# A change to a kernel

A Trainium2 kernel in raw Bass. Each change is traced through the code before it is run; then its result is given, and at the end why.

## The inputs

The reference program's inputs, by name, type and shape:

~~~text
x: float32 [1, 256, 512]
ctx_1024: float32 [1, 25088, 512]
L0_xattn_Wq: float32 [128, 512]
L0_xattn_bq: float32 [128]
L0_xattn_Wk: float32 [128, 512]
L0_xattn_bk: float32 [128]
L0_xattn_Wv: float32 [512, 512]
L0_xattn_bv: float32 [512]
L0_attn_W_kv_down: float32 [512, 128]
L0_attn_W_k_up: float32 [128, 512]
L0_attn_W_v_up: float32 [128, 512]
L0_attn_W_q: float32 [512, 512]
L0_attn_W_q_rope: float32 [512, 32]
L0_attn_W_k_rope: float32 [128, 32]
L0_attn_W_o: float32 [512, 512]
L0_ffn_gate_w: float32 [8, 512]
L0_ffn_wg: float32 [8, 512, 128]
L0_ffn_wu: float32 [8, 512, 128]
L0_ffn_wd: float32 [8, 128, 512]
~~~

## The kernel

This version passes the check below. Parts that the changes do not touch are left out, as marked.

~~~python
from contextlib import ExitStack
import concourse.bass as bass
from concourse import mybir
ALU = mybir.AluOpType
ACT = mybir.ActivationFunctionType
F32 = mybir.dt.float32
F32R = mybir.dt.float32r
BF16 = mybir.dt.bfloat16
U32 = mybir.dt.uint32
AX_X = mybir.AxisListType.X
P = 128
T = 256
D = 512
# ... lines 14 to 16 left out
HALF = (slice(0, TILE // 2), slice(TILE // 2, TILE))
# ... lines 18 to 20 left out
class Steps:
    def __init__(self, sem, names, inc=1):
        self.sem, self.names, self.inc, self.done = sem, list(names), inc, 0
        self.value = {n: inc * (i + 1) for i, n in enumerate(self.names)}
        assert len(self.value) == len(self.names)
    def of(self, name):
        return self.sem, self.value[name]
    def mark(self, name):
        assert self.names[self.done] == name, (self.names[self.done], name)
        self.done += 1
        return self.sem, self.inc
class Named:
    pass
def half(r):
    return slice(r * P, r * P + P)
def flat(t):
    return t.rearrange("p a b -> p (a b)")
def signals(nc, ctx, NB):
    def steps(name, names, inc=1):
        return Steps(ctx.enter_context(nc.semaphore("s_" + name)), names, inc)
    s = Named()
    tiles, last = range(NB), NB - 1
    halves = [(b, k) for b in tiles for k in range(2)]
    pairs = [(p, u) for p in range(NU) for u in range(2)]
    s.dx = [steps(f"dx{r}", ["x"], 16) for r in range(2)]
    s.dwk, s.did, s.dbk, s.dwq, s.dwq2, s.dwo = (steps(n, ["w"], 16) for n in ("dwk", "did", "dbk", "dwq", "dwq2", "dwo"))
    s.dt = [steps(f"dt{k}", [b for b in tiles if b != 1], 16) for k in range(2)]
    s.dtb = [steps(f"dt{k}b", [1], 16) for k in range(2)]
    s.dn0 = steps("dn0", tiles, 16)
    s.dn1 = steps("dn1", [b for b in tiles if b != 1], 16)
    s.dn1b = steps("dn1b", [1], 16)
    s.dlate = steps("dlate", range(10), 16)
    s.dup = steps("dup", range(10), 16)
    s.dwd = [steps(f"dwd{k}", [k, k + 2], 16) for k in range(2)]
    s.dout = steps("dout", range(3), 16)
    s.wz = steps("wz", ["wz"])
    s.pz = steps("pz", ["zacc", "one"])
    s.eps = steps("eps", ["eps"])
    s.sq0 = steps("sq0", ["sq"])
    s.wkh, s.wkl = steps("wkh", ["w"]), steps("wkl", ["w"])
    s.ln = steps("ln", [(n, "first", r) for r in range(2) for n in ("stats", "aggr")] + ["eps", "rec", "mul", "add", "inv"] +
                 [(n, m) for m in range(4) for n in ("stats", "aggr", "eps", "rec", "add", "inv")])
# ... lines 63 to 70 stand in the diff
    s.kp, s.kph, s.kpl = (steps(n, tiles) for n in ("kp", "kph", "kpl"))
    s.qp, s.qph, s.qpl = (steps(n, ["q"]) for n in ("qp", "qph", "qpl"))
    s.s, s.zf = steps("s", halves), steps("zf", halves)
    s.zh, s.zl, s.za = (steps(n, tiles) for n in ("zh", "zl", "za"))
# ... lines 75 to 86 stand in the diff
    s.hqh, s.hql, s.ck, s.ckv, s.qr, s.kr, s.k, s.v = (
        steps(n, range(2)) for n in ("hqh", "hql", "ck", "ckv", "qr", "kr", "k", "v"))
    s.ve_v, s.ve_a = steps("ve_v", [0]), steps("ve_a", [1])
    s.kaa = steps("kaa", [(0, 0), (0, 1), (0, 2), (1, 0), (1, 1)])
    s.kav = steps("kav", [(0, 3), (1, 2), (1, 3)])
    s.rt = steps("rt", [(r, k) for r in range(2) for k in range(3)])
    s.ro = [steps(f"ro{r}", [(w, u) for w in range(2) for u in range(2)], 16) for r in range(2)]
    s.q = steps("q", range(4))
    s.qaa = steps("qaa", [(0, 0), (0, 2), (1, 0), (1, 2), (3, 0), (3, 1), (3, 2)])
    s.qav = steps("qav", [(0, 1), (0, 3), (1, 1), (1, 3), (2, 0), (2, 1), (2, 2), (2, 3), (3, 3)])
    s.ss, s.mx, s.tr = (steps(n, pairs) for n in ("ss", "mx", "tr"))
    s.ex = steps("ex", [(p, u, c) for p, u in pairs for c in range(4 // (UNITS[p][0] + 1))])
    s.wta = steps("wta", [(2, 0), (3, 0), (4, 0), (4, 1), (5, 0), (5, 1)])
    s.wtv = steps("wtv", [(0, 0), (0, 1), (1, 0), (1, 1), (2, 1), (3, 1)])
    s.pv = steps("pv", [0, 2, 1, 3, 4, 5])
    s.rc = steps("rc", [("inv", 0), ("wide", 0), ("inv", 1), ("wide", 1)])
    s.rr, s.rrs, s.ae, s.al, s.wo = (steps(n, range(2)) for n in ("rr", "rr_s", "ae", "al", "wo"))
    s.ah = steps("ah", [0, (1, 0), (1, 1)])
    s.lneh, s.lnel, s.lg = (steps(n, range(2)) for n in ("lne_h", "lne_l", "lg"))
    s.gt = steps("gt", [(n, r) for r in range(2) for n in ("copy", "max", "index", "float", "hot", "wide")])
# ... lines 107 to 118 left out
def program(nc, x, ctxn, ctxt, wkt, wqt, wvt, bqk, bv, kvd, kup, vup, wq, qrope, krope, wo, gate, wg, wu, wd,
# ... lines 120 to 122 left out
    with ExitStack() as ctx:
# ... lines 124 to 133 left out
        def bank(i):
            return ps[i // 2][:, 512 * (i % 2):512 * (i % 2) + 512]
# ... lines 136 to 150 left out
        id_s = sb("id_s", [P, P])
        x_s = sb("x_s", [P, 2, D])
        h_s = sb("h_s", [P, 2, D])
        yTh = once("yTh", [P, 4, T], F32R)
        hT = sb("hT", [P, 4, T])
        yTl = once("yTl", [P, 4, T], F32R)
# ... lines 157 to 163 left out
        wvh = sb("wvh", [P, 4, D], F32R)
# ... lines 165 to 167 left out
        wvl = sb("wvl", [P, 4, D], F32R)
# ... lines 169 to 186 left out
        wql = sm("wql", [P, 4, D], F32R)
# ... lines 188 to 199 left out
        wqh = once("wqh", [P, 4, D], F32R)
        hTh = sb("hTh", [P, 4, T], F32R)
        hTl = sb("hTl", [P, 4, T], F32R)
        wo_s = once("wo_s", [P, 4, D])
        wol = sb("wol", [P, 4, D], F32R)
        woh = sb("woh", [P, 4, D], F32R)
# ... lines 206 to 217 left out
        qk = sa("qk", [P, 16, T])
        qa, ka = qk[:, 0:8], qk[:, 8:16]
# ... lines 220 to 222 left out
        rtx.close()
        wT = [sa(f"wT{i}", [P, 512]) for i in range(4)]
        att.close()
        gm = [sb(f"gm{i}", [P, 512]) for i in range(2)]
        g2 = [sb(f"g2{i}", [P, 512]) for i in range(2)]
        it = sb("it", [P, 8, P])
        itc = [sb(f"itc{i}", [P, P]) for i in range(2)]
        ixw = [sb(f"ixw{i}", [P, P]) for i in range(2)]
        tih = [sb(f"tih{i}", [P, P], F32R) for i in range(2)]
        til = [sb(f"til{i}", [P, P]) for i in range(2)]
        itl = [sb(f"itl{i}", [P, 8, P], F32R) for i in range(2)]
        itp = sb("itp", [P, 2, P])
        itn = sb("itn", [P, P])
        o_s = sb("o_s", [P, 2, D])
        sb("rest", [P, 512])
        wgh = sb("wgh", [P, 4, 8, P], F32R)
        wgl = sb("wgl", [P, 4, 8, P], F32R)
        wuh = sb("wuh", [P, 4, 8, P], F32R)
        wul = sb("wul", [P, 4, 8, P], F32R)
# ... lines 242 to 247 stand in the diff
        late = [(kvd_s[:], kvd), (qr_s[:], qrope), (kr_s[:], krope), (kup_s[:], kup), (vup_s[:], vup),
                (gate_s[:], gate), (cs_s[:], cossin), (mk_s[:], mask), (io_s[:], iota), (bv_s[:], bv)]
        ups = [tuple(flat(t[:, 2 * k:2 * k + 2]) for t in (wvt, wvh, wvl)) for k in range(2)]
        ups += [tuple(flat(t[:, c]) for t in m) for m in ((wg, wgh, wgl), (wu, wuh, wul)) for c in range(4)]
        mv = st[:, 12:16].rearrange("p (r k) -> p r k", r=2)
        SB, TB = ((4, 6), (5, 7)), (0, 3)
        UB, IB = ((5, 7), (4, 0)), (6, 3)
        AB = (1, 2, 5)
        IC = (bank(3)[:, 0:P], bank(2)[:, 0:P])
        SIDES = ((2, slice(0, T)), (5, slice(T, D)))
        def stat(k, n=2):
            return st[:, k:k + n]
        def col(m, k, n=1):
            return st[:, 32 * (m % 2) + k:32 * (m % 2) + k + n]
        def raw_t(b):
            return raw1 if b == 1 else rawt
        def raw_n(b, k):
            return wst if (b, k) == (1, 1) else rawn[:, HALF[k]]
        def t_landed(b, k):
# ... lines 267 to 274 left out
        def chunks(bk):
            return bank(bk).rearrange("p (c n) -> p c n", c=4)
# ... lines 277 to 282 left out
        def _(e):
# ... lines 284 to 302 left out
            e.wait_ge(*s.lnt.of(("first", 1)))
# ... lines 304 to 332 left out
            e.dma_start(wo_s[:], wo).then_inc(*s.dwo.mark("w"))
            wdp = [flat(wd[:, 2 * k:2 * k + 2, :]) for k in range(4)]
            e.wait_ge(*s.kp.of(last))
            e.dma_start(wds[0][:], wdp[0]).then_inc(*s.dwd[0].mark(0))
            e.wait_ge(*s.av1.of("y"))
            e.dma_start(wds[1][:], wdp[1]).then_inc(*s.dwd[1].mark(1))
            for r in range(2):
                n = half(r)
                e.wait_ge(*s.rt.of((r, 2)))
                for w, part in enumerate((qa, ka)):
                    a = rt[:, 2, w, n].rearrange("p (o n) -> p o n", o=1).to_broadcast([32, 8, P])
                    for u in range(2):
                        e.dma_start(part[64 * u + 32:64 * u + 64, :, n], a).then_inc(*s.ro[r].mark((w, u)))
            for k in range(2):
                e.wait_ge(*s.wdl.of(k))
                e.dma_start(wds[k][:], wdp[k + 2]).then_inc(*s.dwd[k].mark(k + 2))
            for i, (r, cols) in enumerate(((0, slice(0, D)), (1, SIDES[0][1]), (1, SIDES[1][1]))):
                e.wait_ge(*s.o.of(i))
                e.dma_start(outr[:, r, cols], o_s[:, r, cols]).then_inc(*s.dout.mark(i))
            e.wait_ge(*s.dout.of(2))
        @block.gpsimd
        def _(e):
# ... lines 355 to 360 stand in the diff
                return e.activation(dst, src, ACT.Copy, scale=scale)
            def table(fn, c=1):
                return e.activation(sq[0:1, c:c + 1], sq[0:1, 0:1], fn)
            def split_t(b, k):
                e.wait_ge(*t_landed(b, k).of(b))
                if b == 1:
                    e.wait_ge(*s.kw.of(k))
                    e.wait_ge(*s.tl.of((0, k)))
                copy(th[:, HALF[k]], raw_t(b)[:, HALF[k]]).then_inc(*s.th.mark((b, k)))
            def split_n(b, k):
                e.wait_ge(*n_landed(b, k).of(b))
                if k == 0 and b >= 2:
                    e.wait_ge(*s.av.of(b - 2))
                if k == 1 and 1 <= b < last:
                    e.wait_ge(*s.avh.of(b - 1))
                copy(n_part(nh, th, b, k), raw_n(b, k)).then_inc(*s.nh.mark((b, k)))
            def key_part(b):
                e.wait_ge(*s.kp.of(b))
                e.activation(kph[:], bank(b % 2), ACT.Identity, bias=bqk_s[:, 1:2]).then_inc(*s.kph.mark(b))
            def weights(b):
                for g in range(2):
# ... lines 382 to 385 left out
                    gs = slice(512 * g, 512 * g + 512)
                    e.activation(zf[:, gs], bank(2 + g), ACT.Sigmoid, scale=SC).then_inc(*s.zf.mark((b, g)))
                if b == 0:
                    e.wait_ge(*s.zf.of((0, 0)))
                    copy(zh[0][:, 0:512], zf[:, 0:512]).then_inc(*s.zh0.mark("zh"))
                e.wait_ge(*s.zf.of((b, 1)))
                if b == 0:
                    copy(zh[0][:, 512:1024], zf[:, 512:1024]).then_inc(*s.zh.mark(0))
                else:
                    copy(zh[b % 2][:], zf[:]).then_inc(*s.zh.mark(b))
            def query_weights(k):
# ... lines 397 to 400 left out
                n = slice(2 * k, 2 * k + 2)
                copy(flat(wqh[:, n]), flat(wq_s[:, n]), -0.125).then_inc(*s.wqh.mark(k))
            e.dma_start(wk_s[:], wkt).then_inc(*s.dwk.mark("w"))
            e.dma_start(id_s[:], ident).then_inc(*s.did.mark("w"))
# ... lines 405 to 408 left out
            copy(wkh[:], wk_s[:]).then_inc(*s.wkh.mark("w"))
            e.wait_ge(*s.ln.of(("aggr", "first", 1)))
            e.wait_ge(*s.eps.of("eps"))
            e.activation(stat(18), mv[:, :, 1], ACT.Sqrt, bias=eps_s[:]).then_inc(*s.lnq.mark("first"))
            split_t(0, 0)
            split_t(0, 1)
            e.wait_ge(*s.lnt.of(("first", 0)))
            copy(hT[:, :, 0:P], chunks(6), 2.0).then_inc(*s.lne_a.mark("first"))
# ... lines 417 to 424 left out
            for b in range(NB - 1):
# ... lines 426 to 439 left out
                if i is not None:
                    e.wait_ge(*s.dup.of(i))
                    copy(ups[i][1], wst).then_inc(*s.uph.mark(i))
            weights(last)
            def sum_turned(step, r, c, bk):
                e.wait_ge(*s.yt.of(step))
                copy(yTh[:, c, half(r)], chunks(bk)[:, c]).then_inc(*s.yt_e.mark(step))
            def output_weights(k):
                n = slice(2 * k, 2 * k + 2)
                copy(flat(woh[:, n]), flat(wo_s[:, n])).then_inc(*s.woh.mark(k))
            def root(m):
                e.wait_ge(*s.ln.of(("aggr", m)))
                e.activation(col(m, 14), col(m, 9), ACT.Sqrt, bias=eps_s[:]).then_inc(*s.lnq.mark(m))
            def key_copies(r, bk, part):
                src = bank(bk).rearrange("p (t n) -> p t n", t=4)
                for i in part:
                    copy(ka[64 * (i % 2):64 * (i % 2) + 32, i // 2::2, half(r)],
                         src[32 * i:32 * i + 32]).then_inc(*s.kaa.mark((r, i)))
            def value_copy(r, bk):
                e.wait_ge(*s.v.of(r))
                copy(v_s[:, r, :], bank(bk)).then_inc(*s.ve_a.mark(r))
            def latent(r, bk):
                e.wait_ge(*s.ck.of(r))
                copy(ckv[:, half(r)], bank(bk)[:, 0:P]).then_inc(*s.ckv.mark(r))
            def query_copies(t, bk, part=(0, 2)):
                e.wait_ge(*s.q.of(t))
                for i in part:
                    copy(qa[64 * (i % 2):64 * (i % 2) + 32, 2 * t + i // 2, :],
                         bank(bk)[32 * i:32 * i + 32, 0:T]).then_inc(*s.qaa.mark((t, i)))
            table(ACT.Sqrt)
            e.wait_ge(*s.av0.of("y"))
            copy(y_s[:, 0, :], bank(4)).then_inc(*s.ya.mark(0))
# ... lines 472 to 495 stand in the diff
            latent(1, 5)
            key_copies(0, 4, range(1, 3))
            table(ACT.Exp)
            query_copies(0, 1)
            query_copies(1, 5)
            e.wait_ge(*s.k.of(1))
            key_copies(1, 3, range(2))
            value_copy(1, 0)
            def exps(p):
                qt, heads = UNITS[p]
                n, cs = P * (qt + 1), 4 // (qt + 1)
                for u in range(2):
                    w, k = w_s[2 * (p % 2) + u], 2 * p + u
                    e.wait_ge(*s.mx.of((p, u)))
                    if p >= 2:
                        e.wait_ge(*s.tr.of((p - 2, u)))
                    for c in range(cs):
                        h = heads[u + 2 * c]
                        e.activation(w[:, n * c:n * c + n], sbank(p, u)[:, n * c:n * c + n], ACT.Exp,
                                     bias=sm_s[:, k, 4 + c:5 + c], scale=-1.0,
                                     accum_out=esum[:, qt, h:h + 1]).then_inc(*s.ex.mark((p, u, c)))
            def weights_out(p, u):
# ... lines 518 to 520 left out
                copy(wT[2 * (p % 2) + u][:], bank(TB[u])).then_inc(*s.wta.mark((p, u)))
# ... lines 522 to 528 left out
            copy(rr, bank(0)).then_inc(*s.rrs.mark(0))
# ... lines 530 to 535 left out
            root(2)
# ... lines 537 to 540 left out
            copy(rr, bank(4)).then_inc(*s.rrs.mark(1))
            def norm_high(r, bk):
                e.wait_ge(*s.lnt.of(2 + r))
                copy(hTh[:, :, half(r)], chunks(bk), 2.0).then_inc(*s.lneh.mark(r))
            def norm_full(r, bk):
                e.wait_ge(*s.lnel.of(r))
                copy(hT[:, :, half(r)], chunks(bk), 2.0).then_inc(*s.lne_a.mark(2 + r))
            def down_high(k):
                e.wait_ge(*s.dwd[k % 2].of(k))
                copy(flat(wdh[:, 2 * k:2 * k + 2]), wds[k % 2][:]).then_inc(*s.wdh.mark(k))
            def square(r, k):
                e.wait_ge(*s.gu.of((r, k, 0)))
                e.wait_ge(*s.gt.of(("hot", r)))
                for i in range(4):
                    x_ = 4 * k + i
                    m = e.activation(gm[k][:, half(i)], bank(UB[k][0])[:, half(i)], ACT.Relu, scale=oh[:, r, x_:x_ + 1])
# ... lines 557 to 561 left out
            def turned(r):
                e.wait_ge(*s.ti.of(r))
                copy(tih[r][:], bank(IB[r])[:, 0:P]).then_inc(*s.tih.mark(r))
            norm_high(0, 6)
            norm_full(0, 6)
            root(3)
# ... lines 568 to 581 left out
        def _(e):
            def split_t(b, k):
# ... lines 584 to 588 left out
                e.tensor_tensor(tl[:, n], raw_t(b)[:, n], th[:, n], ALU.subtract).then_inc(*s.tl.mark((b, k)))
            def split_n(b, k):
# ... lines 591 to 598 left out
                e.tensor_tensor(n_part(nl, tl, b, k), raw_n(b, k), n_part(nh, th, b, k),
                                ALU.subtract).then_inc(*s.nl.mark((b, k)))
            def key_part(b):
                e.wait_ge(*s.kph.of(b))
                e.scalar_tensor_tensor(out=kpl[:], in0=bank(b % 2), scalar=bqk_s[:, 1:2], in1=kph[:],
                                       op0=ALU.add, op1=ALU.subtract).then_inc(*s.kpl.mark(b))
            def weights(b):
                e.wait_ge(*s.zh.of(b))
                e.tensor_tensor(zl[b % 2][:], zf[:], zh[b % 2][:], ALU.subtract).then_inc(*s.zl.mark(b))
# ... lines 608 to 611 left out
            def query_weights(k):
                n = slice(2 * k, 2 * k + 2)
                e.wait_ge(*s.wqh.of(k))
                e.scalar_tensor_tensor(out=flat(wql[:, n]), in0=flat(wq_s[:, n]), scalar=-0.125, in1=flat(wqh[:, n]),
                                       op0=ALU.mult, op1=ALU.subtract).then_inc(*s.wql.mark(k))
            e.memset(eps_s[:], EPS).then_inc(*s.eps.mark("eps"))
            e.memset(sq[:], 1.0).then_inc(*s.sq0.mark("sq"))
            for r in range(2):
                e.wait_ge(*s.dx[r].of("x"))
                e.bn_stats(st[:, 6 * r:6 * r + 6], x_s[:, r, :]).then_inc(*s.ln.mark(("stats", "first", r)))
                e.wait_ge(*s.ln.of(("stats", "first", r)))
                e.bn_aggr(mv[:, r, :], st[:, 6 * r:6 * r + 6]).then_inc(*s.ln.mark(("aggr", "first", r)))
            e.wait_ge(*s.ln.of(("aggr", "first", 1)))
            e.tensor_scalar(stat(16), mv[:, :, 1], EPS, None, ALU.add).then_inc(*s.ln.mark("eps"))
            e.wait_ge(*s.lnq.of("first"))
            e.reciprocal(stat(20), stat(18)).then_inc(*s.ln.mark("rec"))
            e.wait_ge(*s.ln.of("rec"))
            e.tensor_tensor(stat(22), stat(16), stat(20), ALU.mult).then_inc(*s.ln.mark("mul"))
# ... lines 630 to 634 left out
            for r in range(2):
                e.tensor_scalar(h_s[:, r, :], x_s[:, r, :], mv[:, r, 0:1], stat(26 + r, 1),
                                ALU.subtract, ALU.mult).then_inc(*s.lnh.mark(("first", r)))
            e.wait_ge(*s.wkh.of("w"))
            e.tensor_tensor(wkl[:], wk_s[:], wkh[:], ALU.subtract).then_inc(*s.wkl.mark("w"))
            split_t(0, 0)
            e.wait_ge(*s.lnt.of(("first", 1)))
            e.tensor_scalar(hT[:, :, P:T], chunks(7), 2.0, None, ALU.mult).then_inc(*s.lne_v.mark("first"))
# ... lines 643 to 645 left out
            e.scalar_tensor_tensor(out=qpl[:], in0=bank(6)[:, 0:T], scalar=bqk_s[:, 0:1], in1=qph[:],
                                   op0=ALU.add, op1=ALU.subtract).then_inc(*s.qpl.mark("q"))
            key_part(0)
            split_t(1, 1)
            split_n(0, 0)
            for b in range(NB - 1):
                weights(b)
                if b == 0:
                    split_n(0, 1)
                weight_sum(b)
                key_part(b + 1)
                if b + 2 < NB:
                    split_t(b + 2, 0)
                    split_t(b + 2, 1)
                split_n(b + 1, 0)
                split_n(b + 1, 1)
                if b >= NB - 3:
                    query_weights(b - (NB - 3))
                i = up_turn(b)
                if i is not None:
                    e.wait_ge(*s.uph.of(i))
                    e.tensor_tensor(ups[i][2], wst, ups[i][1], ALU.subtract).then_inc(*s.upl.mark(i))
            weights(last)
            weight_sum(last)
# ... lines 670 to 686 stand in the diff
                e.tensor_tensor(flat(wol[:, n]), flat(wo_s[:, n]), flat(woh[:, n]), ALU.subtract).then_inc(*s.wol.mark(k))
            def norm_stats(m, bk):
                r = m % 2
                e.tensor_tensor(x1[:, r, :], bank(bk), x1[:, r, :], ALU.add).then_inc(*s.x1.mark(m))
                e.wait_ge(*s.x1.of(m))
                e.bn_stats(col(m, 0, 6), x1[:, r, :]).then_inc(*s.ln.mark(("stats", m)))
                e.wait_ge(*s.ln.of(("stats", m)))
                e.bn_aggr(col(m, 8, 2), col(m, 0, 6)).then_inc(*s.ln.mark(("aggr", m)))
                e.wait_ge(*s.ln.of(("aggr", m)))
                e.tensor_scalar(col(m, 12), col(m, 9), EPS, None, ALU.add).then_inc(*s.ln.mark(("eps", m)))
            def norm_rows(m):
                r = m % 2
                e.wait_ge(*s.lnq.of(m))
                e.reciprocal(col(m, 16), col(m, 14)).then_inc(*s.ln.mark(("rec", m)))
                e.wait_ge(*s.ln.of(("rec", m)))
                e.scalar_tensor_tensor(out=col(m, 18), in0=col(m, 12), scalar=col(m, 16), in1=col(m, 14),
                                       op0=ALU.mult, op1=ALU.add).then_inc(*s.ln.mark(("add", m)))
                e.wait_ge(*s.ln.of(("add", m)))
                e.reciprocal(col(m, 20), col(m, 18)).then_inc(*s.ln.mark(("inv", m)))
                e.wait_ge(*s.ln.of(("inv", m)))
                e.tensor_scalar(h_s[:, r, :], x1[:, r, :], col(m, 8), col(m, 20),
                                ALU.subtract, ALU.mult).then_inc(*s.lnh.mark(m))
            def query_low(r):
                e.wait_ge(*s.hqh.of(r))
                e.tensor_tensor(hql[:, :, half(r)], hT[:, :, half(r)], hqh[:, :, half(r)],
                                ALU.subtract).then_inc(*s.hql.mark(r))
            def rope(r, bk):
                n = half(r)
# ... lines 715 to 717 left out
                for k in range(2):
                    a = bank(bk)[32 * k:32 * k + 32, 0:T].rearrange("p (w n) -> p w n", w=2)
                    e.tensor_tensor(rt[:, k, :, n], a, cs2[32 * k:32 * k + 32, :, n],
                                    ALU.mult).then_inc(*s.rt.mark((r, k)))
                e.wait_ge(*s.rt.of((r, 1)))
                e.tensor_tensor(rt[:, 2, :, n], rt[:, 0, :, n], rt[:, 1, :, n], ALU.add).then_inc(*s.rt.mark((r, 2)))
            def key_copies(r, bk, part):
                e.wait_ge(*s.k.of(r))
                src = bank(bk).rearrange("p (t n) -> p t n", t=4)
                for i in part:
                    e.tensor_copy(ka[64 * (i % 2):64 * (i % 2) + 32, i // 2::2, half(r)],
                                  src[32 * i:32 * i + 32]).then_inc(*s.kav.mark((r, i)))
            def value_copy(r, bk):
                e.wait_ge(*s.v.of(r))
                e.tensor_copy(v_s[:, r, :], bank(bk)).then_inc(*s.ve_v.mark(r))
            def query_copies(t, bk, part=(1, 3)):
                e.wait_ge(*s.q.of(t))
                for i in part:
                    e.tensor_copy(qa[64 * (i % 2):64 * (i % 2) + 32, 2 * t + i // 2, :],
                                  bank(bk)[32 * i:32 * i + 32, 0:T]).then_inc(*s.qav.mark((t, i)))
            sum_turned(0)
            e.wait_ge(*s.zs1.of("z"))
            e.tensor_copy(zcol[:], bank(0)[:, 0:2]).then_inc(*s.zr.mark("z"))
            e.wait_ge(*s.zr.of("z"))
            e.wait_ge(*s.dlate.of(9))
            for r in range(2):
                e.scalar_tensor_tensor(out=x_s[:, r, :], in0=bv_s[:], scalar=zcol[:, r:r + 1], in1=x_s[:, r, :],
                                       op0=ALU.mult, op1=ALU.add).then_inc(*s.xb.mark(r))
            output_weights(0)
            e.wait_ge(*s.xp.of(0))
# ... lines 748 to 764 stand in the diff
            value_copy(0, 6)
            query_copies(0, 1)
            query_copies(1, 5)
            key_copies(1, 3, range(2, 4))
            def maxima(p):
                c = 4 // (UNITS[p][0] + 1)
                for u in range(2):
                    e.wait_ge(*s.ss.of((p, u)))
                    e.tensor_reduce(sm_s[:, 2 * p + u, 4:4 + c], sbank(p, u).rearrange("p (c n) -> p c n", c=c),
                                    AX_X, ALU.min).then_inc(*s.mx.mark((p, u)))
            def weights_out(p, u):
                e.wait_ge(*s.tr.of((p, u)))
                if p >= 2:
                    e.wait_ge(*s.pv.of(p - 2))
                e.tensor_copy(wT[2 * (p % 2) + u][:], bank(TB[u])).then_inc(*s.wtv.mark((p, u)))
            def sums(qt):
                p = max(p for p in range(NU) if UNITS[p][0] == qt)
                e.wait_ge(*s.ex.of((p, 1, 3 if qt == 0 else 1)))
                e.reciprocal(einv[:, qt, :], esum[:, qt, :]).then_inc(*s.rc.mark(("inv", qt)))
# ... lines 784 to 786 left out
            src = [chunks(bk) for bk in AB]
            parts = (slice(0, 3), slice(3, 4))
            r4 = rr[:].rearrange("p (t n) -> p t n", t=4)
            def out_high(qt):
                e.wait_ge(*s.rrs.of(qt))
                if qt == 0:
                    e.wait_ge(*s.pv.of(2))
                    e.tensor_tensor(aTh[:, :, half(0)], src[0], r4, ALU.mult).then_inc(*s.ah.mark(0))
                else:
                    for w, c in enumerate(parts):
                        e.wait_ge(*s.pv.of(4 + w))
                        e.tensor_tensor(aTh[:, c, half(1)], src[1 + w][:, c], r4[:, c], ALU.mult).then_inc(*s.ah.mark((1, w)))
            def out_low(qt):
                n = half(qt)
                if qt:
                    e.tensor_tensor(aT[:, parts[0], n], src[1][:, parts[0]], r4[:, parts[0]], ALU.mult)
                    e.tensor_tensor(aT[:, parts[1], n], src[2][:, parts[1]], r4[:, parts[1]], ALU.mult).then_inc(*s.ae.mark(1))
                else:
                    e.tensor_tensor(aT[:, :, n], src[0], r4, ALU.mult).then_inc(*s.ae.mark(0))
                e.wait_ge(*s.ae.of(qt))
                e.tensor_tensor(aTl[:, :, n], aT[:, :, n], aTh[:, :, n], ALU.subtract).then_inc(*s.al.mark(qt))
# ... lines 808 to 830 left out
            def norm_low(r, bk):
                n = half(r)
                e.wait_ge(*s.lneh.of(r))
                e.scalar_tensor_tensor(out=hTl[:, :, n], in0=chunks(bk), scalar=2.0, in1=hTh[:, :, n],
                                       op0=ALU.mult, op1=ALU.subtract).then_inc(*s.lnel.mark(r))
            def down_low(k):
                n = slice(2 * k, 2 * k + 2)
                e.wait_ge(*s.wdh.of(k))
                e.tensor_tensor(flat(wdl[:, n]), wds[k % 2][:], flat(wdh[:, n]), ALU.subtract).then_inc(*s.wdl.mark(k))
            def route(r, bk):
                e.wait_ge(*s.lg.of(r))
                e.tensor_copy(lg[:, r, :], bank(bk)[:, 0:8]).then_inc(*s.gt.mark(("copy", r)))
                e.wait_ge(*s.gt.of(("copy", r)))
# ... lines 844 to 851 left out
            def inter(r, k):
# ... lines 853 to 856 left out
                e.tensor_tensor(flat(it[:, 4 * k:4 * k + 4]), bank(UB[k][1]), g2[k][:], ALU.mult).then_inc(*s.it.mark((r, k)))
# ... lines 858 to 874 left out
            def turned(r):
                e.wait_ge(*s.tih.of(r))
                e.tensor_tensor(til[r][:], bank(IB[r])[:, 0:P], tih[r][:], ALU.subtract).then_inc(*s.til.mark(r))
            def dealt(r, g):
                w = slice(2 * g, 2 * g + 2)
# ... lines 880 to 882 left out
                for o, a, step in ((ith, tih, s.ith), (itl, til, s.itl)):
                    a = a[r][:].rearrange("p (o n) -> p o n", o=1).to_broadcast([P, 2, P])
                    e.tensor_tensor(o[r][:, w, :], hot[r][:, w, :], a, ALU.mult).then_inc(*step.mark((r, g)))
# ... lines 886 to 915 left out
            result(0, 0, 0, bank(1), slice(0, D))
# ... lines 917 to 919 left out
            for i, (b, cols) in enumerate(SIDES):
                result(1 + i, 1, (1, i), bank(b)[:, 0:T], cols)
        @block.tensor
        def _(e):
            def mm(o, w, x, start, stop):
                return e.matmul(o, w, x, start=start, stop=stop)
            KEYS = [(wkh, th), (wkl, th), (wkh, tl)]
            def key(b, i, c):
                w, t = KEYS[i]
                return mm(bank(b % 2), w[:, c * P:(c + 1) * P], t[:, c * 512:(c + 1) * 512],
# ... lines 930 to 937 left out
            def score(b, i, j):
                k, w = [(kph, qph), (kph, qpl), (kpl, qph)][i]
                return mm(bank(2 + j // 2)[:, T * (j % 2):T * (j % 2) + T], k[:, j * P:(j + 1) * P], w[:],
# ... lines 941 to 951 left out
            def value(b, j, r, i):
                z, parts, spare = [(zh, nh, th), (zl, nh, th), (zh, nl, tl)][i]
                n = n_part(parts, spare, b, j // 2)[:, (j % 2) * D:(j % 2) * D + D]
                return mm(bank(4 + r), z[b % 2][:, j * T + r * P:j * T + r * P + P], n,
# ... lines 956 to 1005 left out
            def transposes(src, r, bk):
                for k in range(4):
                    m = e.transpose(bank(bk)[:, k * P:(k + 1) * P], src[:, r, k * P:(k + 1) * P], id_s[:])
                return m
            e.wait_ge(*s.wz.of("wz"))
            for _ in range(17):
                mm(bank(7), wz[:, 0:P], wz[:], True, True)
            e.wait_ge(*s.did.of("w"))
            for r in range(2):
                e.wait_ge(*s.lnh.of(("first", r)))
                transposes(h_s, r, 6 + r).then_inc(*s.lnt.mark(("first", r)))
# ... lines 1017 to 1029 left out
            e.wait_ge(*s.lne_a.of("first"))
            e.wait_ge(*s.lne_v.of("first"))
            e.wait_ge(*s.dwq.of("w"))
            for c in range(4):
                m = mm(bank(6)[:, 0:T], wq0[:, c * P:(c + 1) * P], hT[:, c, :], c == 0, c == 3)
# ... lines 1035 to 1049 left out
                        m.then_inc(*s.s.mark((0, j // 2)))
            e.wait_ge(*s.th.of((1, 1)))
            for i, c in ((0, 2), (0, 3), (1, 2), (1, 3)):
                key(1, i, c)
            e.wait_ge(*s.tl.of((1, 0)))
            key(1, 2, 0)
            key(1, 2, 1)
            e.wait_ge(*s.tl.of((1, 1)))
            key(1, 2, 2)
            key(1, 2, 3).then_inc(*s.kp.mark(1))
            values(0)
            for b in range(1, NB - 1):
                scores(b)
                keys(b + 1)
                if b < NB - 2:
                    values(b)
            row_values(last - 1, 0, (2, 3), True)
            scores(last)
            row_values(last - 1, 1, (2,), False)
            last_values(0).then_inc(*s.av0.mark("y"))
# ... lines 1070 to 1082 stand in the diff
                return m
            def latents(r, b_c, b_q):
                n = half(r)
                project(bank(b_c)[:, 0:P], kvd_s, n).then_inc(*s.ck.mark(r))
                e.wait_ge(*s.x1.of(r))
                project(bank(b_q)[:, 0:P], qr_s, n).then_inc(*s.qr.mark(r))
                e.wait_ge(*s.ckv.of(r))
                mm(bank(b_q)[:, P:T], kr_s[:], ckv[:, n], True, True).then_inc(*s.kr.mark(r))
            def keys_up(r, b_k):
                n = half(r)
                for t in range(4):
                    m = mm(bank(b_k)[:, P * t:P * t + P], kup_s[:, P * t:P * t + P], ckv[:, n], t == 0, t == 3)
                m.then_inc(*s.k.mark(r))
            def values_up(r, b_v, k):
                w = slice(T * k, T * k + T)
                return mm(bank(b_v)[:, w], ckv[:, half(r)], vup_s[:, w], k == 0, k == 1)
            def query(t, bk):
                n = half(t)
                for i, (w, h) in enumerate(((wqh, hqh), (wql, hqh), (wqh, hql))):
                    if t == 0:
                        for step in ((s.hqh, s.wqh), (s.wql,), (s.hql,))[i]:
                            e.wait_ge(*step.of(1))
                    for c in range(4):
                        m = mm(bank(bk)[:, 0:T], w[:, c, n], h[:, c, :], (i, c) == (0, 0), (i, c) == (2, 3))
                m.then_inc(*s.q.mark(t))
            e.wait_ge(*s.ya.of(0))
            transposes(y_s, 0, 6).then_inc(*s.yt.mark(0))
            value(last, 0, 1, 2)
            value(last, 0, 1, 1)
            e.wait_ge(*s.zs.of("z"))
            e.wait_ge(*s.pz.of("one"))
            for r in range(2):
                m = mm(bank(0)[:, r:r + 1], zsum[:, half(r)], one_s[:], True, True)
            m.then_inc(*s.zs1.mark("z"))
# ... lines 1117 to 1140 stand in the diff
            e.wait_ge(*s.lnh.of(1))
            for k in range(4):
# ... lines 1143 to 1150 stand in the diff
            keys_up(1, 3)
            values_up(1, 0, 0)
            values_up(1, 0, 1).then_inc(*s.v.mark(1))
            def head_scores(p):
                qt, heads = UNITS[p]
                n = P * (qt + 1)
                for i, h in enumerate(heads):
                    u, k = h % 2, i // 2
                    rows = slice(64 * u, 64 * u + 64)
                    mm(sbank(p, u)[:, n * k:n * k + n], qa[rows, h // 2, half(qt)], ka[rows, h // 2, 0:n],
                       i < 2, False)
                c = 512 // n
                for u in range(2):
                    o = sbank(p, u).rearrange("p (c n) -> p c n", c=c)[:, :, n - P:n]
                    mm(o, mk_s[:, 1, :], mk_s[:, 0:1, :].to_broadcast([P, c, P]), False, True).then_inc(*s.ss.mark((p, u)))
            def weights_turn(p):
                for u in range(2):
                    e.wait_ge(*s.ex.of((p, u, 4 // (UNITS[p][0] + 1) - 1)))
                    if p:
                        e.wait_ge(*weights_t(p - 1, u))
                    for c in range(4):
                        m = e.transpose(bank(TB[u])[:, c * P:c * P + P], w_s[2 * (p % 2) + u][:, c * P:c * P + P], id_s[:])
                    m.then_inc(*s.tr.mark((p, u)))
            def head_values(p):
                qt, heads = UNITS[p]
                for kt in range(qt + 1):
                    for i, h in enumerate(heads):
# ... lines 1178 to 1180 left out
                        m = mm(bank(o)[d:d + 32, t * P:t * P + P], v_s[:, kt, 32 * h:32 * h + 32],
# ... lines 1182 to 1184 left out
            def sums_spread(qt, bk):
                e.wait_ge(*s.rc.of(("wide", qt)))
                for t in range(4):
                    m = e.transpose(bank(bk)[:, P * t:P * t + P], eexp[:, 4 * t:4 * t + 4, :].rearrange("p h o -> p (h o)"),
                                    id_s[:])
                m.then_inc(*s.rr.mark(qt))
            def project_o(r, bk):
                n = half(r)
                e.wait_ge(*s.ah.of((1, 0) if r else 0))
                for i, (t, w) in enumerate(((aTh, woh), (aTh, wol), (aTl, woh))):
                    if i == 2:
                        e.wait_ge(*s.al.of(r))
                    for c in range(4):
                        if r and (i, c) == (0, 3):
                            e.wait_ge(*s.ah.of((1, 1)))
                        m = mm(bank(bk), t[:, c, n], w[:, c, :], (i, c) == (0, 0), (i, c) == (2, 3))
# ... lines 1201 to 1212 left out
            e.wait_ge(*s.kaa.of((1, 1)))
            e.wait_ge(*s.kav.of((1, 3)))
            head_scores(1)
            e.wait_ge(*s.ve_a.of(1))
            weights_turn(0)
            e.wait_ge(*s.qaa.of((3, 2)))
            e.wait_ge(*s.qav.of((3, 3)))
            head_scores(2)
            weights_turn(1)
            head_values(0)
            head_scores(3)
            weights_turn(2)
            head_scores(4)
            e.wait_ge(*weights_t(2, 0))
            sums_spread(0, 0)
            e.wait_ge(*weights_t(2, 1))
            head_values(2)
            head_values(1)
            e.wait_ge(*s.ex.of((3, 1, 1)))
# ... lines 1232 to 1238 stand in the diff
            head_values(3)
            weights_turn(5)
            sums_spread(1, 4)
            head_values(4)
            e.wait_ge(*weights_t(5, 1))
            head_values(5)
            def logits(r, bk):
                e.wait_ge(*s.lne_a.of(2 + r))
                for c in range(4):
                    m = mm(bank(bk)[:, 0:8], hT[:, c, half(r)], gate_s[:, c, :], c == 0, c == 3)
                m.then_inc(*s.lg.mark(r))
            def turn_index(r):
                e.wait_ge(*s.gt.of(("wide", r)))
                e.transpose(IC[r], ixw[r][:], id_s[:]).then_inc(*s.tx.mark(r))
            def turn(r):
                e.wait_ge(*s.fold.of((r, 1)))
                e.transpose(bank(IB[r])[:, 0:P], itc[r][:], id_s[:]).then_inc(*s.ti.mark(r))
            def experts_up(r, k, j):
                wh, wl = ((wgh, wgl), (wuh, wul))[j]
                n = 0
                for c in range(4):
                    for w, h in ((wh, hTh), (wl, hTh), (wh, hTl)):
                        n += 1
                        m = mm(bank(UB[k][j]), h[:, c, half(r)], flat(w[:, c, 4 * k:4 * k + 4, :]), n == 1, n == 12)
                m.then_inc(*s.gu.mark((r, k, j)))
            def down(r, o, experts, cols, wait_weights=False):
                for x_ in experts:
# ... lines 1266 to 1270 left out
                    for j, (t, w) in enumerate(((ith, wdh), (ith, wdl), (itl, wdh))):
                        m = mm(o, t[r][:, x_, :], w[:, x_, cols], (x_, j) == (experts[0], 0) and not (r == 0 and x_),
# ... lines 1273 to 1276 left out
            transposes(h_s, 0, 6).then_inc(*s.lnt.mark(2))
# ... lines 1278 to 1286 left out
            transposes(h_s, 1, 2).then_inc(*s.lnt.mark(3))
# ... lines 1288 to 1303 left out
            down(0, bank(1), range(4), slice(0, D), True)
            turn(1)
            down(0, bank(1), range(4, 8), slice(0, D), True).then_inc(*s.wd.mark(0))
            down(1, bank(7), range(6), slice(0, D)).then_inc(*s.wd.mark((1, "wide")))
            for i, (b, cols) in enumerate(SIDES):
# ... lines 1309 to 1363 left out
~~~

## The check

Each version is built for the chip and then run in the instruction-level simulator with its race detector on. The run must end, and the outputs must be finite and agree with the reference within bounds. A version can fail by a data race, a semaphore race, a deadlock, NaN or inf, wrong values, a read of memory that it has not written, or a refusal by the build. The simulator fills memory that was never written with NaN and refuses most reads of bytes that still belong to an earlier tile.

## Change 1, to the kernel above

~~~diff
--- before.py
+++ after.py
@@ -63,8 +63,8 @@
     s.lnq = steps("lnq", ["first", 0, 1, 2, 3])
     s.lnh = steps("lnh", [("first", 0), ("first", 1), 0, 1, 2, 3])
     s.lnt = steps("lnt", [("first", 0), ("first", 1), 0, (1, 0), (1, 1), (1, 2), (1, 3), 2, 3])
-    s.lne_a = steps("lne_a", ["first", 1, 2, 3])
-    s.lne_v = steps("lne_v", ["first", 0, 1])
+    s.lne_a = steps("lne_a", ["first", 0, (1, 0), (1, 1), 2, 3])
+    s.lne_v = steps("lne_v", ["first", 0])
     s.th, s.tl, s.nh, s.nl = (steps(n, halves) for n in ("th", "tl", "nh", "nl"))
     s.kw = steps("kw", range(2))
     s.kl = steps("kl", ["kl"])
@@ -75,12 +75,15 @@
     s.zh0 = steps("zh0", ["zh"])
     s.av, s.avh = (steps(n, range(NB - 2)) for n in ("av", "avh"))
     s.uph, s.upl = (steps(n, range(10)) for n in ("uph", "upl"))
-    s.wqh, s.wql, s.woh, s.wol = (steps(n, range(2)) for n in ("wqh", "wql", "woh", "wol"))
+    s.wqh, s.wql, s.woh = (steps(n, range(2)) for n in ("wqh", "wql", "woh"))
+    s.wol, s.wol_p = steps("wol", [0]), steps("wol_p", [1])
     s.zs, s.zs1, s.zr = (steps(n, ["z"]) for n in ("zs", "zs1", "zr"))
     s.xb = steps("xb", range(2))
     s.av0, s.av1 = steps("av0", ["y"]), steps("av1", ["y"])
     s.ya = steps("ya", [0, (1, 0), (1, 1)])
-    s.yt, s.yt_e, s.yt_l = (steps(n, [0, (1, 0), (1, 1)]) for n in ("yt", "yt_e", "yt_l"))
+    s.yt, s.yt_e = (steps(n, [0, (1, 0), (1, 1)]) for n in ("yt", "yt_e"))
+    s.yt_l, s.yt_p = steps("yt_l", [0]), steps("yt_p", [(1, 0), (1, 1)])
+    s.yt_f = steps("yt_f", [(1, 0), (1, 1)])
     s.xp = steps("xp", range(2))
     s.x1 = steps("x1", range(4))
     s.cs = steps("cs", range(2))
@@ -242,6 +245,7 @@
         wq0 = zf
         wst = flat(h_s[:])
         x1, y_s = x_s, h_s
+        yTf = qk[:, 0:2, :].rearrange("p a (b n) -> p (a b) n", b=2)
         xr = x.rearrange("a (r p) d -> p (a r) d", p=P)
         outr = out.rearrange("a (r p) d -> p (a r) d", p=P)
         ctn = ctxn.rearrange("(b p j) d -> b p (j d)", p=P, j=4)
@@ -355,6 +359,15 @@
             e.memset(wz[:], 0.0).then_inc(*s.wz.mark("wz"))
             e.memset(zacc[:], 0.0).then_inc(*s.pz.mark("zacc"))
             e.memset(one_s[:], 1.0).then_inc(*s.pz.mark("one"))
+            for w in range(2):
+                c = slice(2 * w, 2 * w + 2)
+                e.wait_ge(*s.yt_f.of((1, w)))
+                e.wait_ge(*s.yt_e.of((1, w)))
+                e.tensor_tensor(yTl[:, c, half(1)], yTf[:, c], yTh[:, c, half(1)],
+                                ALU.subtract).then_inc(*s.yt_p.mark((1, w)))
+            e.wait_ge(*s.woh.of(1))
+            n = slice(2, 4)
+            e.tensor_tensor(flat(wol[:, n]), flat(wo_s[:, n]), flat(woh[:, n]), ALU.subtract).then_inc(*s.wol_p.mark(1))
         @block.scalar
         def _(e):
             def copy(dst, src, scale=1.0):
@@ -472,24 +485,31 @@
             sum_turned(0, 0, slice(0, 4), 6)
             e.wait_ge(*s.dwo.of("w"))
             output_weights(0)
-            root(0)
             e.wait_ge(*s.av1.of("y"))
             for w, cols in enumerate((slice(0, T), slice(T, D))):
                 copy(y_s[:, 1, cols], bank(5)[:, cols]).then_inc(*s.ya.mark((1, w)))
             for w in range(2):
                 sum_turned((1, w), 1, slice(2 * w, 2 * w + 2), (7, 4)[w])
-            output_weights(1)
+            for w in range(2):
+                c = slice(2 * w, 2 * w + 2)
+                copy(yTf[:, c], chunks((7, 4)[w])[:, c]).then_inc(*s.yt_f.mark((1, w)))
+            root(0)
             e.wait_ge(*s.dlate.of(9))
             for w, f in enumerate((-0.125, 1.0)):
                 copy(cs2[:, w, :], cs_s[:], f).then_inc(*s.cs.mark(w))
+            output_weights(1)
+            e.wait_ge(*s.lnt.of(0))
+            copy(hT[:, 2:4, half(0)], chunks(4)[:, 2:4], 2.0).then_inc(*s.lne_a.mark(0))
             e.wait_ge(*s.lne_v.of(0))
+            e.wait_ge(*s.lne_a.of(0))
             copy(hqh[:, :, half(0)], hT[:, :, half(0)]).then_inc(*s.hqh.mark(0))
             latent(0, 1)
             root(1)
-            e.wait_ge(*s.lnt.of((1, 3)))
-            copy(hT[:, 2:4, half(1)], chunks(7)[:, 2:4], 2.0).then_inc(*s.lne_a.mark(1))
-            e.wait_ge(*s.lne_v.of(1))
-            e.wait_ge(*s.lne_a.of(1))
+            for w in range(2):
+                c = slice(2 * w, 2 * w + 2)
+                e.wait_ge(*s.lnt.of((1, 2 * w + 1)))
+                copy(hT[:, c, half(1)], chunks((0, 7)[w])[:, c], 2.0).then_inc(*s.lne_a.mark((1, w)))
+            e.wait_ge(*s.lne_a.of((1, 1)))
             copy(hqh[:, :, half(1)], hT[:, :, half(1)]).then_inc(*s.hqh.mark(1))
             e.wait_ge(*s.k.of(0))
             key_copies(0, 4, range(1))
@@ -670,17 +690,9 @@
             e.wait_ge(*s.za.of(last))
             e.tensor_reduce(zsum[:], zacc[:].rearrange("p (j n) -> p n j", j=4), AX_X, ALU.add).then_inc(*s.zs.mark("z"))
             def sum_turned(r):
-                if r == 0:
-                    e.wait_ge(*s.yt_e.of(0))
-                    e.wait_ge(*s.zs.of("z"))
-                    e.tensor_tensor(yTl[:, :, half(r)], chunks(6), yTh[:, :, half(r)],
-                                    ALU.subtract).then_inc(*s.yt_l.mark(0))
-                else:
-                    for w in range(2):
-                        c = slice(2 * w, 2 * w + 2)
-                        e.wait_ge(*s.yt_e.of((1, w)))
-                        e.tensor_tensor(yTl[:, c, half(r)], chunks((7, 4)[w])[:, c], yTh[:, c, half(r)],
-                                        ALU.subtract).then_inc(*s.yt_l.mark((1, w)))
+                e.wait_ge(*s.yt_e.of(r))
+                e.wait_ge(*s.zs.of("z"))
+                e.tensor_tensor(yTl[:, :, half(r)], chunks(6), yTh[:, :, half(r)], ALU.subtract).then_inc(*s.yt_l.mark(r))
             def output_weights(k):
                 n = slice(2 * k, 2 * k + 2)
                 e.wait_ge(*s.woh.of(k))
@@ -748,17 +760,13 @@
             e.wait_ge(*s.xb.of(1))
             norm_stats(0, 2)
             norm_rows(0)
-            sum_turned(1)
             e.wait_ge(*s.lnt.of(0))
-            e.tensor_scalar(hT[:, :, half(0)], chunks(0), 2.0, None, ALU.mult).then_inc(*s.lne_v.mark(0))
-            output_weights(1)
-            query_low(0)
+            e.tensor_scalar(hT[:, 0:2, half(0)], chunks(0)[:, 0:2], 2.0, None, ALU.mult).then_inc(*s.lne_v.mark(0))
             e.wait_ge(*s.xp.of(1))
             norm_stats(1, 3)
             norm_rows(1)
-            e.wait_ge(*s.lnt.of((1, 1)))
-            e.tensor_scalar(hT[:, 0:2, half(1)], chunks(0)[:, 0:2], 2.0, None, ALU.mult).then_inc(*s.lne_v.mark(1))
             rope(0, 2)
+            query_low(0)
             query_low(1)
             key_copies(0, 4, range(3, 4))
             rope(1, 7)
@@ -1070,13 +1078,17 @@
             for i in range(3):
                 value(last - 1, 3, 1, i)
             value(last, 0, 1, 0)
-            def project_v(r, bk):
-                for i, (t, w) in enumerate(((yTh, wvh), (yTh, wvl), (yTl, wvh))):
-                    for c in range(4):
-                        if i != 1 and c % 2 == 0:
-                            e.wait_ge(*(s.yt_l if i else s.yt_e).of((1, c // 2) if r else 0))
-                        m = mm(bank(bk), t[:, c, half(r)], w[:, c, :], (i, c) == (0, 0), (i, c) == (2, 3))
-                m.then_inc(*s.xp.mark(r))
+            def project_v(r, bk, part):
+                for n in part:
+                    i, c = n // 4, n % 4
+                    t, w = ((yTh, wvh), (yTh, wvl), (yTl, wvh))[i]
+                    if i == 0 and c % 2 == 0:
+                        e.wait_ge(*s.yt_e.of((1, c // 2) if r else 0))
+                    if i == 2 and c % 2 == 0:
+                        e.wait_ge(*(s.yt_p.of((1, c // 2)) if r else s.yt_l.of(0)))
+                    m = mm(bank(bk), t[:, c, half(r)], w[:, c, :], n == 0, n == 11)
+                if n == 11:
+                    m.then_inc(*s.xp.mark(r))
             def project(o, w, n):
                 for c in range(4):
                     m = mm(o, w[:, c, :], hT[:, c, n], c == 0, c == 3)
@@ -1117,24 +1129,29 @@
             e.wait_ge(*s.upl.of(1))
             e.wait_ge(*s.zf.of((last, 1)))
             value(last, 1, 1, 0)
-            project_v(0, 2)
+            project_v(0, 2, range(8))
             value(last, 1, 1, 1)
             value(last, 1, 1, 2)
             for j in (2, 3):
                 for i in range(3):
                     m = value(last, j, 1, i)
             m.then_inc(*s.av1.mark("y"))
+            project_v(0, 2, range(8, 12))
             for k in range(4):
                 if k % 2 == 0:
                     e.wait_ge(*s.ya.of((1, k // 2)))
                 m = e.transpose(bank(7 if k < 2 else 4)[:, k * P:(k + 1) * P], y_s[:, 1, k * P:(k + 1) * P], id_s[:])
                 if k % 2:
                     m.then_inc(*s.yt.mark((1, k // 2)))
+            project_v(1, 3, range(11))
             e.wait_ge(*s.lnh.of(0))
             e.wait_ge(*s.zr.of("z"))
-            transposes(h_s, 0, 0).then_inc(*s.lnt.mark(0))
-            project_v(1, 3)
+            for k in range(4):
+                m = e.transpose(bank(0 if k < 2 else 4)[:, k * P:(k + 1) * P], h_s[:, 0, k * P:(k + 1) * P], id_s[:])
+            m.then_inc(*s.lnt.mark(0))
+            project_v(1, 3, range(11, 12))
             e.wait_ge(*s.lne_v.of(0))
+            e.wait_ge(*s.lne_a.of(0))
             latents(0, 1, 2)
             keys_up(0, 4)
             values_up(0, 6, 0)
@@ -1143,8 +1160,7 @@
                 e.transpose(bank(0 if k < 2 else 7)[:, k * P:(k + 1) * P], h_s[:, 1, k * P:(k + 1) * P],
                             id_s[:]).then_inc(*s.lnt.mark((1, k)))
             values_up(0, 6, 1).then_inc(*s.v.mark(0))
-            e.wait_ge(*s.lne_v.of(1))
-            e.wait_ge(*s.lne_a.of(1))
+            e.wait_ge(*s.lne_a.of((1, 1)))
             latents(1, 5, 7)
             query(0, 1)
             query(1, 5)
@@ -1232,7 +1248,8 @@
             head_scores(5)
             e.wait_ge(*s.rrs.of(0))
             weights_turn(3)
-            e.wait_ge(*s.wol.of(1))
+            e.wait_ge(*s.wol.of(0))
+            e.wait_ge(*s.wol_p.of(1))
             e.wait_ge(*s.ex.of((4, 1, 1)))
             project_o(0, 6)
             weights_turn(4)
~~~

### Trace

**Step 1. The hunks in order.**
- Signals: `lne_a` becomes first, 0, (1,0), (1,1), 2, 3. `lne_v` becomes first, 0. `wol` splits into `wol` [0] and `wol_p` [1]. `yt_l` splits into `yt_l` [0] and `yt_p` [(1,0),(1,1)]. `yt_f` is new.
- `yTf` is a view of `qk[:, 0:2, :]`.
- GpSimd gains two subtractions into `yTl` half 1 and one into `wol` half 1.
- ScalarE copies banks 7 and 4 to `yTf`, moves `root(0)` and `output_weights(1)`, and takes over parts of `hT`.
- VectorE loses `sum_turned(1)`, `output_weights(1)` and the `hT` half 1 work; `query_low(0)` moves after `rope(0, 2)`.
- TensorE splits `project_v` into parts on banks 2 and 3, puts row 0's transposes in banks 0 and 4, and changes its waits.

**Step 2. Names and counts.** `lne_a` values are 1 to 6. ScalarE marks "first", then 0, (1,0), (1,1), and `norm_full` marks 2 and 3, in list order. `lne_v` is marked "first" and 0 by VectorE. `wol` is marked 0 by VectorE and `wol_p` 1 by GpSimd, so each semaphore has a single incrementing engine. The printed users of removed names (`yt_l.of((1, ..))`, `wol.of(1)`, `lne_v.of(1)`, `lne_a.of(1)`) are all rewritten. Left-out lines cannot be searched for others.

**Step 3. Shape and legality of the GpSimd work.** `qk[:, 0:2, :]` is [128, 2, 256], and the rearrange gives [128, 4, 128] with a uniform 128-element step. `yTf[:, c]` is [128, 2, 128], the same as `chunks(7)[:, c]` and `yTh[:, c, half(1)]`. The Trainium skill's PSUM page says GpSimd cannot touch PSUM. All operands (`yTf`, `yTh`, `yTl`, `wo_s`, `woh`, `wol`) are SBUF, and the detour through `yTf` keeps that rule. Each subtraction stays within its own partitions, so no Q7 core reads another core's output.

**Step 4. Does GpSimd read landed data?** For w = 0, ScalarE's `sum_turned` waits `yt` (1,0), writes `yTh` and marks `yt_e` (1,0); the later copy writes `yTf` and marks `yt_f` (1,0). GpSimd waits for both. Trip w = 1 is the same with bank 4, chunks 2:4. For `wol`, GpSimd waits `woh.of(1)`. ScalarE marks that after `e.wait_ge(*s.dwo.of("w"))`, so `wo_s` has also landed.

**Step 5. Is `yTf` overwritten before GpSimd has read it?** The later writers of `qa` slots 0 and 1 are `query_copies(0, 1)` on both engines and the `ro` DMAs. The copies wait `q` (0), and the DMAs wait `rt` (r, 2), which VectorE writes after reading TensorE's result in bank 2 (r = 0) or bank 7 (r = 1). TensorE passes `project_v(1, 3, range(11))` before either. At n = 8 that waits `yt_p` (1,0), and at n = 10 `yt_p` (1,1). Both GpSimd reads have completed by then. For `rope(0, 2)` the exact waits are left out (lines 715 to 717), but it consumes the later projection.

**Step 6. What lived under `qk` earlier?** `qk` is now written sooner than before. Its placement is left out. Tiles of the context loop are finished: `yt` (1,w) follows `ya` (1,w), which follows `av1`, so TensorE's last value matmuls are done. VectorE's loop work and the `zacc` reduction precede `zs`, which TensorE waits before `zs1` and hence before `yt` (1,w). A tile used only by `project_v` or the weight splits would be the exception. Nothing printed places one there, though the address stays unseen.

**Step 7. Is GpSimd's write into `yTl` ordered against the old `zs` wait?** VectorE's row 0 code waits `zs` before writing `yTl`, which suggests shared bytes with the reduction's operands. GpSimd has no direct `zs` wait. The chain is `zs` to TensorE's `e.wait_ge(*s.zs.of("z"))`, then `yt` (1,w), `yt_e`, and GpSimd. TensorE's reads of `zsum` for `zs1` also precede `yt` (1,w), and the PE completes matmuls in program order.

**Step 8. Split `project_v`.** Bank 2 starts at n = 0 and stops at n = 11; `range(8)` waits `yt_e` (0) and `range(8, 12)` waits `yt_l` (0) at n = 8 and 10. Between them, values go to bank 5. Bank 3 takes n = 0..10, then transposes go to banks 0 and 4, then n = 11. No start flag falls in an open bank: the Trainium skill's PSUM page limits a clear to the written bank and its quadrants. `xp` is marked only in the call where n reaches 11, once per row.

**Step 9. Banks 0, 4 and 7.** Row 0's transposes reuse bank 4 columns 256..511, which ScalarE read for `yTh` and `yTf`. TensorE has passed `yt_p` (1,1), which implies `yt_e` (1,1) and `yt_f` (1,1). Bank 0 is guarded by `zr`. `lnt` (0) comes after all four transposes; VectorE then reads bank 0 and ScalarE bank 4, which are separate banks. `keys_up(0, 4)` follows waits for both `lne_v` (0) and `lne_a` (0). Row 1 writes bank 0, then bank 7; ScalarE reads bank 0 after `lnt` (1,1) while TensorE may write only bank 7 or 6. `latents(1, 5, 7)` and `values_up(1, 0, 0)` follow `lne_a` (1,1), value 4, which covers both reads.

**Step 10. Deadlock?** `root(0)` needs VectorE's statistics after `xp` (0), now marked after `av1`. ScalarE has moved `root(0)` behind its own `av1`, `yt_e` and `yt_f` work, so nothing that `av1` or `yt_p` needs sits behind it. TensorE then waits `lnh` (0), which follows `lnq` (0). `lnt` (0) frees VectorE and ScalarE, and n = 11 gives `xp` (1) without any wait on them. ScalarE reaches `latent(0, 1)` after `lne_v` (0) and its own `lne_a` (0). `root(1)` needs VectorE's `norm_stats(1, 3)`, which comes before `rope(0, 2)`. TensorE's `lnh` (1) follows. `query_low(0)` after the rope blocks nothing: `query` waits `hql` (1) only after `latents(1, 5, 7)`, and `rope(0, 2)` needs only row 0 projections and `cs`. No cycle appears.

**Step 11. Removed VectorE waits.** `norm_rows(1)` overwrites `h_s` row 1, which TensorE transposed as `y_s`; `xp` (1) is later on the PE than those transposes. `query_low(1)` reads `hT` half 1, now written wholly by ScalarE; `hqh` (1) is marked after `lne_a` (1,1). `hqh` (0) reads both writers' columns after `lne_v` (0) and `lne_a` (0). `project_o(0, 6)` waits `wol` (0) and `wol_p` (1), and the latter implies `woh` (1).

**Step 12. Weighing.** No fault was met. The riskiest access is the early `yTf` write into `qk`. Its later overwrites are closed by `project_v`'s `e.wait_ge(*(s.yt_p.of((1, c // 2)) if r else s.yt_l.of(0)))`, and its earlier owners by the chain through `av1` and `zs`, as far as the layout is printed. The forecast is a pass, with the unseen placement of `qk` leaving some chance of a data race.

Verdict before the run: it passes the check (chance of passing: 82 in 100).

### Result

The version passed the check. It also gave the right result on a Trainium2 chip.

## Why change 1 passed

A near version failed with a data race:

~~~text
PsumBankConflict: PSUM bank conflict (core 0): Activation READ(ps0) and the earlier DVE READ(ps0) both use PSUM bank 0, partitions 0-31, and nothing orders them: the earlier instruction is DVE instruction #386 and engine Activation is only synchronized with DVE instructions through #385.
Prior Instruction I-3034 : DVE TensorScalarPtr wait:S[s_lnt]>=3 out=[dt.float32@hT_set:[[1024, 128], [256, 2], [1, 128]]] in=[dt.float32@ps0_set:[[1024, 128], [1, 256]], 2] op0=AluOpType.mult reverse0=False op1=AluOpType.bypass reverse1=False apply_transpose=False is_tensor_scalar_addr=False is_scalar_tensor_tensor=False is_tensor_tensor_scan=False negate_second_output=False  update:S[s_lne_v]++1
[cut]
~~~

From that version to this one:

~~~diff
--- before.py
+++ after.py
@@ -500,5 +500,5 @@
             output_weights(1)
             e.wait_ge(*s.lnt.of(0))
-            copy(hT[:, 2:4, half(0)], chunks(0)[:, 2:4], 2.0).then_inc(*s.lne_a.mark(0))
+            copy(hT[:, 2:4, half(0)], chunks(4)[:, 2:4], 2.0).then_inc(*s.lne_a.mark(0))
             e.wait_ge(*s.lne_v.of(0))
             e.wait_ge(*s.lne_a.of(0))
@@ -1147,5 +1147,7 @@
             e.wait_ge(*s.lnh.of(0))
             e.wait_ge(*s.zr.of("z"))
-            transposes(h_s, 0, 0).then_inc(*s.lnt.mark(0))
+            for k in range(4):
+                m = e.transpose(bank(0 if k < 2 else 4)[:, k * P:(k + 1) * P], h_s[:, 0, k * P:(k + 1) * P], id_s[:])
+            m.then_inc(*s.lnt.mark(0))
             project_v(1, 3, range(11, 12))
             e.wait_ge(*s.lne_v.of(0))
~~~

The place most likely to break is the shared evacuation of row 0's turned norm. VectorE's `e.tensor_scalar(hT[:, 0:2, half(0)], chunks(0)[:, 0:2], ...)` and ScalarE's copy into `hT[:, 2:4, half(0)]` both start once `lnt` reaches 3, with nothing between them. In the near version both read bank 0: columns 0 to 255 and 256 to 511. The message shows the DVE read, with `wait:S[s_lnt]>=3` and `update:S[s_lne_v]++1`, and says Activation knows DVE only through #385, not #386. The part shown prints no Activation instruction; the copy from `chunks(0)[:, 2:4]` is the only ScalarE line that the diff to the passing version changes.

The deciding rule is in the message and in the Trainium skill's PSUM page: two engines may not use one bank and quadrant at once, two reads and disjoint columns included. The page measured this on trn2 as an error with mostly wrong reads; no chip run of the near version is shown.

`bank(0 if k < 2 else 4)` and `chunks(4)[:, 2:4]` give each reader its own bank. Bank 4 is free by then: `project_v(1, 3, range(11))` waits for `yt_p` (1,1) at n = 10, which follows both ScalarE reads of that bank. `keys_up(0, 4)` waits for both `lne_v` (0) and `lne_a` (0).

The trace in hindsight. The forecast was right. Step 9 decided it: it puts VectorE on bank 0 and ScalarE on bank 4 after `lnt` (0), the pair on which the near version failed. It stopped at "which are separate banks" and did not say that one shared bank would break even for two reads. Step 12 instead ranked the early `yTf` write as riskiest.

The recounts hold: `lne_a` (1,1) is 4, and the `yt_p` waits fall at n = 8 and 10.

Steps 5 and 10 rest partly on the left-out start of `rope`, step 6 on the unprinted placement of `qk`, and step 2 could not search left-out lines. The pass shows no fault there in the simulator; the chip run adds only a right result.

To carry over. When an evacuation of one PSUM result is split between VectorE and ScalarE behind the same semaphore value, check that the two parts lie in different banks or quadrants, since two unordered reads of one bank and quadrant already conflict.
